# A change to a kernel

A Trainium2 kernel in raw Bass. Each change is traced through the code before it is run; then its result is given, and at the end why.

## The inputs

From the reference program:

~~~python
kernel_name = 'mk_dlrm_tower_d1_rec_r8_702ea5'
~~~

The reference program's inputs, by name, type and shape:

~~~text
r_dense_x: float32 [2048, 128]
ids: int32 [2048, 26]
tbl_0: float32 [1250, 128]
tbl_1: float32 [12500, 128]
tbl_2: float32 [1250, 128]
tbl_3: float32 [125000, 128]
tbl_4: float32 [1250, 128]
tbl_5: float32 [1250, 128]
tbl_6: float32 [1000, 128]
tbl_7: float32 [1000, 128]
tbl_8: float32 [12500, 128]
tbl_9: float32 [1000, 128]
tbl_10: float32 [1000, 128]
tbl_11: float32 [1000, 128]
tbl_12: float32 [1000, 128]
tbl_13: float32 [1250, 128]
tbl_14: float32 [12500, 128]
tbl_15: float32 [1000, 128]
tbl_16: float32 [1000, 128]
tbl_17: float32 [12500, 128]
tbl_18: float32 [12500, 128]
tbl_19: float32 [1000, 128]
tbl_20: float32 [12500, 128]
tbl_21: float32 [1250, 128]
tbl_22: float32 [1000, 128]
tbl_23: float32 [1250, 128]
tbl_24: float32 [1250, 128]
tbl_25: float32 [12500, 128]
W_top1: float32 [479, 512]
b_top1: float32 [512]
W_top2: float32 [512, 256]
b_top2: float32 [256]
W_top3: float32 [256, 1]
~~~

## The kernel

This version passes the check below.

~~~python
from contextlib import ExitStack
import concourse.bass as bass
from concourse import mybir
F32 = mybir.dt.float32
I32 = mybir.dt.int32
ALU = mybir.AluOpType
ACT = mybir.ActivationFunctionType
B, D, F = 2048, 128, 26
NF = F + 1
H1, H2 = 512, 256
P = 128
SLOT = 32
TILE = P
PAIR = 2 * TILE
STEPS = B // PAIR
S4 = P // SLOT
GROUPS = TILE // S4
QF = 4
QUADS = (NF + QF - 1) // QF
JB = 7
JS = S4 * JB
SETG = 8
SETS = GROUPS // SETG
BANKG = 4
N1, N2 = H1 // P, H2 // P
EVEN = {0: 0, 1: 4, 2: 7}
def quads_before(u, parity):
    return (QUADS * u + 1 - parity) // 2
def tower_kernel(nc, x, ids, tables, w1_pairs, w1_dense, w2, w3, b1, b2, out):
    ctx = ExitStack()
    with ctx:
        sb = lambda name, shape, dt=F32: ctx.enter_context(nc.sbuf_tensor(name, shape, dt))
        ps = lambda name, shape: ctx.enter_context(nc.psum_tensor(name, shape, F32))
        sem = lambda name: ctx.enter_context(nc.semaphore(name))
        ident = sb("ident", [P, P])
        w1z_sb = sb("w1z_sb", [P, JB, H1])
        w1x_sb = sb("w1x_sb", [P, H1])
        w2_sb = sb("w2_sb", [P, N1, H2])
        w3_sb = sb("w3_sb", [P, N2])
        b1_sb = sb("b1_sb", [P, N1])
        b2_sb = sb("b2_sb", [P, N2])
        idx = [sb(f"idx{u}", [P, F], I32) for u in range(2)]
        rows = [sb(f"rows{u}", [P, NF, D]) for u in range(2)]
        emb = [sb(f"emb{u}", [P, TILE, SLOT]) for u in range(2)]
        xT = sb("xT", [P, 2, S4, GROUPS])
        gram = [sb(f"gram{u}", [P, JS, GROUPS]) for u in range(2)]
        z = sb("z", [P, 2 * S4, JB, GROUPS])
        h1 = sb("h1", [P, N1, PAIR])
        h2 = sb("h2", [P, N2, PAIR])
        y_sb = sb("y_sb", [1, B])
        ps_t = [ps(f"ps_t{i}", [P, QF, TILE]) for i in range(2)]
        ps_g = [ps(f"ps_g{i}", [P, 2, 512]) for i in range(2)]
        ps_m = [ps(f"ps_m{i}", [P, 2, PAIR]) for i in range(2)]
        ident_made = sem("ident_made")
        weights_in = sem("weights_in")
        slots_zeroed = sem("slots_zeroed")
        room_seen = sem("room_seen")
        idx_in = [sem(f"idx_in{u}") for u in range(2)]
        x_in = [sem(f"x_in{u}") for u in range(2)]
        rows_in = [[sem(f"rows_in{u}_{k}") for k in range(QUADS)] for u in range(2)]
        quad_transposed = sem("quad_transposed")
        quad_moved = [sem("even_quad_moved"), sem("odd_quad_moved")]
        set_done = sem("set_done")
        set_moved = [sem("set_moved_dve"), sem("set_moved_act")]
        gram_spread = [sem(f"gram_spread{u}") for u in range(2)]
        w1_done = sem("w1_done")
        h1_made = sem("h1_made")
        w2_done = sem("w2_done")
        h2_made = sem("h2_made")
        w3_done = sem("w3_done")
        y_made = sem("y_made")
        y_out = sem("y_out")
        block = ctx.enter_context(nc.Block())
        x_t = x.rearrange("(t p) d -> t p d", p=TILE)
        ids_t = ids.rearrange("(t p) f -> t p f", p=TILE)
        out_row = out.rearrange("b o -> o b")
        quad_fields = [list(range(k * QF, min(NF, (k + 1) * QF))) for k in range(QUADS)]
        SPREADS = 16 * S4 * S4
        @block.gpsimd
        def _(pool):
            nc.gpsimd.memset(ident[:], 0.0).then_inc(ident_made, 1)
            pool.wait_ge(ident_made, 1)
            nc.gpsimd.affine_select(out=ident[:], in_=ident[:], compare_op=ALU.not_equal, fill=1.0, base=0,
                                    pattern=[[-1, P]], channel_multiplier=1).then_inc(ident_made, 1)
            def gather(t, first):
                for u in range(2):
                    pool.wait_ge(idx_in[u], 16 * t + 16)
                    for k in range(QUADS):
                        if not first:
                            pool.wait_ge(quad_transposed, 2 * QUADS * t - 2 * QUADS + QUADS * u + k + 1)
                            pool.sem_inc(room_seen, 1)
                        for f in quad_fields[k]:
                            if f < F:
                                pool.indirect_dma_start(
                                    out=rows[u][:, f, :], out_offset=None, in_=tables[f],
                                    in_offset=bass.IndirectOffsetOnAxis(ap=idx[u][:, f:f + 1], axis=0),
                                ).then_inc(rows_in[u][k], 16)
            gather(0, True)
            with pool.Fori(1, STEPS) as t:
                gather(t, False)
        @block.sync
        def _(sp):
            def load(t, u, first):
                if not first:
                    last = 16 * sum(f < F for f in quad_fields[-1])
                    sp.wait_ge(rows_in[u][QUADS - 1], last * t)
                sp.dma_start(idx[u][:], ids_t[2 * t + u]).then_inc(idx_in[u], 16)
                if not first:
                    sp.wait_ge(quad_transposed, 2 * QUADS * t - QUADS * (1 - u))
                sp.dma_start(rows[u][:, F, :], x_t[2 * t + u]).then_inc(x_in[u], 16)
            def spread(t, u, first):
                if not first and u == 0:
                    sp.wait_ge(w1_done, 2 * t)
                for e in range(2):
                    sp.wait_ge(set_moved[e], 2 * SETS * t + SETS * (u + 1))
                for s in range(S4):
                    for q in range(S4):
                        sp.dma_start(z[SLOT * q:SLOT * (q + 1), S4 * u + s, :, :],
                                     gram[u][SLOT * s:SLOT * (s + 1), JB * q:JB * (q + 1), :]
                                     ).then_inc(gram_spread[u], 16)
            def step(t, first, last):
                for u in range(2):
                    if not last:
                        load(t + 1, u, False)
                    spread(t, u, first)
            load(0, 0, True)
            load(0, 1, True)
            step(0, True, False)
            with sp.Fori(1, STEPS - 1) as t:
                step(t, False, False)
            step(STEPS - 1, False, True)
            sp.wait_ge(y_made, STEPS + 1)
            sp.dma_start(out_row, y_sb[:]).then_inc(y_out, 16)
            sp.wait_ge(y_out, 16)
        def move_quad(eng_wait, copy, t, u, k, first):
            m = QUADS * u + k
            eng_wait(quad_transposed, 2 * QUADS * t + m + 1)
            if k < 2:
                if not first:
                    eng_wait(set_done, 2 * SETS * t - 2 * SETS + SETS * (u + 1))
            n = len(quad_fields[k])
            dst = emb[u][:, :, k * QF:k * QF + n].rearrange("p b f -> p f b")
            if k == QUADS - 1:
                copy(xT[:, u], ps_t[m % 2][:, n - 1, :].rearrange("p (g s) -> p s g", s=S4))
            copy(dst, ps_t[m % 2][:, 0:n, :]).then_inc(quad_moved[m % 2], 1)
        def move_sets(eng_wait, copy, t, u, members, e, first):
            for c in range(SETS):
                eng_wait(set_done, 2 * SETS * t + SETS * u + c + 1)
                if c == 0 and not first:
                    eng_wait(gram_spread[u], SPREADS * t)
                for s in members:
                    for b in range(2):
                        src = ps_g[c % 2][SLOT * s:SLOT * (s + 1), b, 0:BANKG * S4 * NF].rearrange(
                            "p (g s j) -> p s j g", s=S4, j=NF)[:, s]
                        g0 = SETG * c + BANKG * b
                        last = copy(gram[u][SLOT * s:SLOT * (s + 1), 0:NF, g0:g0 + BANKG], src)
                last.then_inc(set_moved[e], 1)
        @block.vector
        def _(dve):
            nc.vector.memset(y_sb[:], 0.0).then_inc(y_made, 1)
            for u in range(2):
                nc.vector.memset(emb[u][:, :, NF:SLOT], 0.0)
                nc.vector.memset(gram[u][:, NF:JS, :], 0.0).then_inc(slots_zeroed, 1)
            def step(t, first):
                for u in range(2):
                    for k in range(QUADS):
                        if (QUADS * u + k) % 2 == 0:
                            move_quad(dve.wait_ge, nc.vector.tensor_copy, t, u, k, first)
                    move_sets(dve.wait_ge, nc.vector.tensor_copy, t, u, (0, 1), 0, first)
                    if u == 0 and not first:
                        finish(t - 1)
            def finish(t):
                dve.wait_ge(w3_done, t + 1)
                nc.vector.tensor_copy(y_sb[:, bass.ts(t, PAIR)].rearrange("o (u g s) -> o u s g", u=2, s=S4),
                                      ps_m[1][0:1, 0, :].rearrange("o (u s g) -> o u s g", u=2, s=S4)).then_inc(y_made, 1)
            step(0, True)
            with dve.Fori(1, STEPS) as t:
                step(t, False)
            finish(STEPS - 1)
        @block.scalar
        def _(act):
            for dst, src in ((b1_sb[:], b1), (b2_sb[:], b2), (w3_sb[:], w3), (w1z_sb[:], w1_pairs), (w1x_sb[:], w1_dense),
                             (w2_sb[:], w2)):
                act.dma_start(dst, src).then_inc(weights_in, 16)
            def layers(t):
                for n in range(N1):
                    act.wait_ge(w1_done, 2 * t + n // 2 + 1)
                    nc.scalar.activation(h1[:, n, :], ps_m[n // 2][:, n % 2, :], ACT.Relu,
                                         bias=b1_sb[:, n:n + 1]).then_inc(h1_made, 1)
            def layer2(t):
                act.wait_ge(w2_done, t + 1)
                for n in range(N2):
                    nc.scalar.activation(h2[:, n, :], ps_m[0][:, n, :], ACT.Relu,
                                         bias=b2_sb[:, n:n + 1]).then_inc(h2_made, 1)
            def step(t, first):
                for u in range(2):
                    for k in range(QUADS):
                        if u == 0 and k == QUADS - 1 and not first:
                            layers(t - 1)
                        if (QUADS * u + k) % 2 == 1:
                            move_quad(act.wait_ge, nc.scalar.copy, t, u, k, first)
                    move_sets(act.wait_ge, nc.scalar.copy, t, u, (2, 3), 1, first)
                    if u == 0 and not first:
                        layer2(t - 1)
            step(0, True)
            act.wait_ge(weights_in, 96)
            with act.Fori(1, STEPS) as t:
                step(t, False)
            layers(STEPS - 1)
            layer2(STEPS - 1)
        @block.tensor
        def _(pe):
            def transposes(t, u, k, first):
                m = QUADS * u + k
                if m >= 2 or not first:
                    pe.wait_ge(quad_moved[m % 2], QUADS * t + m // 2)
                pe.wait_ge(rows_in[u][k], 16 * sum(f < F for f in quad_fields[k]) * (t + 1))
                if k == QUADS - 1:
                    pe.wait_ge(x_in[u], 16 * t + 16)
                for i, f in enumerate(quad_fields[k]):
                    last = nc.tensor.transpose(ps_t[m % 2][:, i, :], rows[u][:, f, :], ident[:])
                last.then_inc(quad_transposed, 1)
            def products(t, u, first):
                for e in range(2):
                    pe.wait_ge(quad_moved[e], QUADS * t + quads_before(u + 1, e))
                for c in range(SETS):
                    if c >= 2 or u == 1 or not first:
                        for e in range(2):
                            pe.wait_ge(set_moved[e], 2 * SETS * t + SETS * u + c - 1)
                    for i in range(SETG):
                        g = SETG * c + i
                        o = (i % BANKG) * S4 * NF
                        last = nc.tensor.matmul(ps_g[c % 2][:, i // BANKG, o:o + S4 * NF],
                                                emb[u][:, S4 * g:S4 * (g + 1), :].rearrange("p s f -> p (s f)"),
                                                emb[u][:, S4 * g:S4 * (g + 1), 0:NF], start=True, stop=True)
                    last.then_inc(set_done, 1)
            def layer1(t):
                for u in range(2):
                    pe.wait_ge(gram_spread[u], SPREADS * t + SPREADS)
                for n in range(N1):
                    if n == N1 // 2:
                        pe.wait_ge(y_made, t + 1)
                    to, cols = ps_m[n // 2][:, n % 2, :], slice(P * n, P * (n + 1))
                    for jj in range(JB):
                        nc.tensor.matmul(to, w1z_sb[:, jj, cols], z[:, :, jj, :], start=jj == 0, stop=False)
                    last = nc.tensor.matmul(to, w1x_sb[:, cols], xT[:].rearrange("p u s g -> p (u s g)"), start=False, stop=True)
                    if n % 2:
                        last.then_inc(w1_done, 1)
            def layer2(t):
                for n in range(N2):
                    for c in range(N1):
                        if n == 0:
                            pe.wait_ge(h1_made, N1 * t + N1)
                        last = nc.tensor.matmul(ps_m[0][:, n, :], w2_sb[:, c, P * n:P * (n + 1)], h1[:, c, :],
                                                start=c == 0, stop=c == N1 - 1)
                last.then_inc(w2_done, 1)
            def layer3(t):
                pe.wait_ge(h2_made, N2 * t + N2)
                for n in range(N2):
                    last = nc.tensor.matmul(ps_m[1][0:1, 0, :], w3_sb[:, n:n + 1], h2[:, n, :], start=n == 0, stop=n == N2 - 1)
                last.then_inc(w3_done, 1)
            def step(t, first):
                for u in range(2):
                    for k in range(QUADS):
                        if u == 0 and k == QUADS - 1 and not first:
                            layer1(t - 1)
                        transposes(t, u, k, first)
                    products(t, u, first)
                    if u == 0 and not first:
                        layer2(t - 1)
                        layer3(t - 1)
            pe.wait_ge(ident_made, 2)
            pe.wait_ge(slots_zeroed, 2)
            pe.wait_ge(weights_in, 96)
            step(0, True)
            with pe.Fori(1, STEPS) as t:
                step(t, False)
            layer1(STEPS - 1)
            layer2(STEPS - 1)
            layer3(STEPS - 1)
def kernel(**inputs):
    import numpy as np
    import concourse.bacc as bacc
    from concourse.bass_utils import run_bass_kernel_spmd
    arrays = {name: np.ascontiguousarray(a) for name, a in inputs.items()}
    w1 = arrays.pop("W_top1")
    pairs = NF * (NF - 1) // 2
    i, j = np.triu_indices(NF, k=1)
    laid = np.zeros((S4, SLOT, JB, H1), w1.dtype)
    laid[j // JB, i, j % JB] = w1[:pairs]
    arrays["w1_pairs"] = laid.reshape(P, JB, H1)
    arrays["w1_dense"] = np.ascontiguousarray(w1[pairs:])
    arrays["w2"] = np.ascontiguousarray(arrays.pop("W_top2").reshape(N1, P, H2).transpose(1, 0, 2))
    arrays["w3"] = np.ascontiguousarray(arrays.pop("W_top3").reshape(N2, P).T)
    arrays["b1"] = np.ascontiguousarray(arrays.pop("b_top1").reshape(N1, P).T)
    arrays["b2"] = np.ascontiguousarray(arrays.pop("b_top2").reshape(N2, P).T)
    nc = bacc.Bacc("TRN2", target_bir_lowering=False, num_devices=1)
    ap = {name: nc.dram_tensor(name, a.shape, mybir.dt.from_np(a.dtype), kind="ExternalInput").ap()
          for name, a in arrays.items()}
    out = nc.dram_tensor("y", (B, 1), F32, kind="ExternalOutput").ap()
    tower_kernel(nc, ap["r_dense_x"], ap["ids"], [ap[f"tbl_{f}"] for f in range(F)], ap["w1_pairs"], ap["w1_dense"],
                 ap["w2"], ap["w3"], ap["b1"], ap["b2"], out)
    return run_bass_kernel_spmd(nc, [arrays], core_ids=[0]).results[0]["y"]
~~~

## The check

Each version is built for the chip and then run in the instruction-level simulator with its race detector on. The run must end, and the outputs must be finite and agree with the reference within bounds. A version can fail by a data race, a semaphore race, a deadlock, NaN or inf, wrong values, a read of memory that it has not written, or a refusal by the build. The simulator fills memory that was never written with NaN and refuses most reads of bytes that still belong to an earlier tile.

## Change 1, to the kernel above

~~~diff
--- before.py
+++ after.py
@@ -2,6 +2,7 @@
 import concourse.bass as bass
 from concourse import mybir
 F32 = mybir.dt.float32
+F32R = mybir.dt.float32r
 I32 = mybir.dt.int32
 ALU = mybir.AluOpType
 ACT = mybir.ActivationFunctionType
@@ -15,73 +16,138 @@
 STEPS = B // PAIR
 S4 = P // SLOT
 GROUPS = TILE // S4
-QF = 4
-QUADS = (NF + QF - 1) // QF
 JB = 7
 JS = S4 * JB
-SETG = 8
+GW = 256
+SETG = 4
 SETS = GROUPS // SETG
-BANKG = 4
 N1, N2 = H1 // P, H2 // P
-EVEN = {0: 0, 1: 4, 2: 7}
-def quads_before(u, parity):
-    return (QUADS * u + 1 - parity) // 2
-def tower_kernel(nc, x, ids, tables, w1_pairs, w1_dense, w2, w3, b1, b2, out):
+OH_FIELDS = (6, 7, 9, 10, 11, 12, 15)
+OH_ROWS = 1000
+KT = 8
+OH_P = OH_ROWS // KT
+KH = KT // 2
+NOH = len(OH_FIELDS)
+HALVES = 2 * NOH
+ITEMS = [list(range(i, min(NOH, i + 2))) for i in range(0, NOH, 2)]
+NI = len(ITEMS)
+GATHERED = tuple(f for f in range(F) if f not in OH_FIELDS)
+NG = len(GATHERED)
+XS = NG
+OS = NG + 1
+SLOT_OF = GATHERED + (F,) + OH_FIELDS
+QF = 4
+QUADS = (NG + 1) // QF
+assert QUADS * QF == NG + 1 and NI % 2 == 0
+def tower_kernel(nc, x, ids, ids_oh, gathered, oh_tables, w1_pairs, w1_dense, w2, w3, b1, b2, out):
     ctx = ExitStack()
     with ctx:
         sb = lambda name, shape, dt=F32: ctx.enter_context(nc.sbuf_tensor(name, shape, dt))
         ps = lambda name, shape: ctx.enter_context(nc.psum_tensor(name, shape, F32))
         sem = lambda name: ctx.enter_context(nc.semaphore(name))
         ident = sb("ident", [P, P])
-        w1z_sb = sb("w1z_sb", [P, JB, H1])
-        w1x_sb = sb("w1x_sb", [P, H1])
-        w2_sb = sb("w2_sb", [P, N1, H2])
+        row_of = sb("row_of", [P, KT], I32)
+        tab = sb("tab", [P, NOH, 2, KT, D], F32R)
+        w1_sb = sb("w1_sb", [P, 2, JB + 1, H1], F32R)
+        w2_sb = sb("w2_sb", [P, 2, N1, H2], F32R)
         w3_sb = sb("w3_sb", [P, N2])
         b1_sb = sb("b1_sb", [P, N1])
         b2_sb = sb("b2_sb", [P, N2])
         idx = [sb(f"idx{u}", [P, F], I32) for u in range(2)]
-        rows = [sb(f"rows{u}", [P, NF, D]) for u in range(2)]
-        emb = [sb(f"emb{u}", [P, TILE, SLOT]) for u in range(2)]
-        xT = sb("xT", [P, 2, S4, GROUPS])
+        rows = [sb(f"rows{u}", [P, NG + 1, D]) for u in range(2)]
+        ids_b = sb("ids_b", [P, NOH, PAIR], I32)
+        onehot = [sb(f"onehot{r}", [P, KH, PAIR], F32R) for r in range(2)]
+        emb = sb("emb", [P, GROUPS, 2, S4, SLOT], F32R)
+        emb_oh = sb("emb_oh", [P, NOH, TILE])
+        xz = sb("xz", [P, 2, 2, S4, GROUPS], F32R)
         gram = [sb(f"gram{u}", [P, JS, GROUPS]) for u in range(2)]
-        z = sb("z", [P, 2 * S4, JB, GROUPS])
+        zh = sb("zh", [P, 2 * S4, JB, GROUPS], F32R)
+        zl = sb("zl", [P, 2 * S4, JB, GROUPS], F32R)
         h1 = sb("h1", [P, N1, PAIR])
+        h1h = sb("h1h", [P, N1, PAIR], F32R)
+        h1l = sb("h1l", [P, N1, PAIR], F32R)
         h2 = sb("h2", [P, N2, PAIR])
-        y_sb = sb("y_sb", [1, B])
+        y_sb = sb("y_sb", [P, 2 * STEPS])
+        y_rows = sb("y_rows", [2 * STEPS, TILE])
         ps_t = [ps(f"ps_t{i}", [P, QF, TILE]) for i in range(2)]
-        ps_g = [ps(f"ps_g{i}", [P, 2, 512]) for i in range(2)]
+        ps_g = [ps(f"ps_g{i}", [P, SETG, GW]) for i in range(2)]
         ps_m = [ps(f"ps_m{i}", [P, 2, PAIR]) for i in range(2)]
-        ident_made = sem("ident_made")
-        weights_in = sem("weights_in")
-        slots_zeroed = sem("slots_zeroed")
+        consts_made = sem("consts_made")
+        small_in = sem("small_in")
+        chunk_in = [sem(f"chunk_in{r}") for r in range(4)]
+        chunk_h = sem("chunk_h")
+        chunk_l = sem("chunk_l")
+        pads_zeroed = sem("pads_zeroed")
         room_seen = sem("room_seen")
         idx_in = [sem(f"idx_in{u}") for u in range(2)]
+        ids_in = sem("ids_in")
         x_in = [sem(f"x_in{u}") for u in range(2)]
         rows_in = [[sem(f"rows_in{u}_{k}") for k in range(QUADS)] for u in range(2)]
+        onehot_made = sem("onehot_made")
+        onehot_used = sem("onehot_used")
+        item_h = sem("item_h")
+        item_l = sem("item_l")
+        held_h = sem("held_h")
+        held_l = sem("held_l")
         quad_transposed = sem("quad_transposed")
-        quad_moved = [sem("even_quad_moved"), sem("odd_quad_moved")]
+        quad_h = sem("quad_h")
+        quad_l = sem("quad_l")
+        x_kept = sem("x_kept")
         set_done = sem("set_done")
-        set_moved = [sem("set_moved_dve"), sem("set_moved_act")]
+        set_h = sem("set_h")
+        set_moved = sem("set_moved")
         gram_spread = [sem(f"gram_spread{u}") for u in range(2)]
+        z_h = sem("z_h")
+        z_l = sem("z_l")
         w1_done = sem("w1_done")
-        h1_made = sem("h1_made")
+        h1_h = sem("h1_h")
+        h1_l = sem("h1_l")
         w2_done = sem("w2_done")
         h2_made = sem("h2_made")
         w3_done = sem("w3_done")
         y_made = sem("y_made")
+        y_turned = sem("y_turned")
         y_out = sem("y_out")
         block = ctx.enter_context(nc.Block())
+        f32 = lambda ap: ap.bitcast(F32)
         x_t = x.rearrange("(t p) d -> t p d", p=TILE)
         ids_t = ids.rearrange("(t p) f -> t p f", p=TILE)
-        out_row = out.rearrange("b o -> o b")
-        quad_fields = [list(range(k * QF, min(NF, (k + 1) * QF))) for k in range(QUADS)]
+        quad_slots = [range(k * QF, (k + 1) * QF) for k in range(QUADS)]
         SPREADS = 16 * S4 * S4
+        ROWS_IN = [16 * sum(v < NG for v in quad_slots[k]) for k in range(QUADS)]
+        ORDER = [w for k in range(max(NI, QUADS)) for w in
+                 ([("item", k)] if k < NI else []) + ([("quad", k)] if k < QUADS else [])]
+        item_fills = [2 * ITEMS[i][-1] + 2 for i in range(NI)]
+        chunks = []
+        for n in range(NOH):
+            rows_of = oh_tables[n].rearrange("(p k) d -> p k d", k=KT)
+            for a in range(2):
+                ks = slice(KH * a, KH * (a + 1))
+                chunks.append((rows_of[:, ks, :], OH_P, tab[0:OH_P, n, 0, ks, :], tab[0:OH_P, n, 1, ks, :]))
+        TAB_CHUNKS = len(chunks)
+        for jj in range(JB + 1):
+            src = w1_pairs[:, jj, :] if jj < JB else w1_dense
+            chunks.append((src, P, w1_sb[:, 0, jj, :], w1_sb[:, 1, jj, :]))
+        for a in range(2):
+            cs = slice(a * N1 // 2, (a + 1) * N1 // 2)
+            chunks.append((w2[:, cs, :], P, w2_sb[:, 0, cs, :], w2_sb[:, 1, cs, :]))
+        flat = [t[:].rearrange("p a b -> p (a b)") for t in (h1, gram[0], gram[1])]
+        stages = [flat[0][:, 0:512], flat[0][:, 512:1024], flat[1][:, 0:512], flat[2][:, 0:512]]
+        def staged(c):
+            src, parts, hi, _ = chunks[c]
+            at = stages[c % 4][0:parts, :]
+            return at if len(hi.shape) == 2 else at.rearrange("p (a b) -> p a b", a=hi.shape[1])
+        def by_vector(part, slots):
+            return emb[:, :, part, :, slots.start:slots.stop].rearrange("p g s f -> p f g s")
+        def grouped(ap):
+            return ap.rearrange("p f (g s) -> p f g s", s=S4)
         @block.gpsimd
         def _(pool):
-            nc.gpsimd.memset(ident[:], 0.0).then_inc(ident_made, 1)
-            pool.wait_ge(ident_made, 1)
+            nc.gpsimd.memset(ident[:], 0.0).then_inc(consts_made, 1)
+            pool.wait_ge(consts_made, 1)
             nc.gpsimd.affine_select(out=ident[:], in_=ident[:], compare_op=ALU.not_equal, fill=1.0, base=0,
-                                    pattern=[[-1, P]], channel_multiplier=1).then_inc(ident_made, 1)
+                                    pattern=[[-1, P]], channel_multiplier=1).then_inc(consts_made, 1)
+            nc.gpsimd.iota(row_of[:], pattern=[[1, KT]], base=0, channel_multiplier=KT).then_inc(consts_made, 1)
             def gather(t, first):
                 for u in range(2):
                     pool.wait_ge(idx_in[u], 16 * t + 16)
@@ -89,10 +155,11 @@
                         if not first:
                             pool.wait_ge(quad_transposed, 2 * QUADS * t - 2 * QUADS + QUADS * u + k + 1)
                             pool.sem_inc(room_seen, 1)
-                        for f in quad_fields[k]:
-                            if f < F:
+                        for v in quad_slots[k]:
+                            if v < NG:
+                                f = GATHERED[v]
                                 pool.indirect_dma_start(
-                                    out=rows[u][:, f, :], out_offset=None, in_=tables[f],
+                                    out=rows[u][:, v, :], out_offset=None, in_=gathered[v],
                                     in_offset=bass.IndirectOffsetOnAxis(ap=idx[u][:, f:f + 1], axis=0),
                                 ).then_inc(rows_in[u][k], 16)
             gather(0, True)
@@ -102,192 +169,321 @@
         def _(sp):
             def load(t, u, first):
                 if not first:
-                    last = 16 * sum(f < F for f in quad_fields[-1])
-                    sp.wait_ge(rows_in[u][QUADS - 1], last * t)
+                    sp.wait_ge(rows_in[u][QUADS - 1], ROWS_IN[-1] * t)
                 sp.dma_start(idx[u][:], ids_t[2 * t + u]).then_inc(idx_in[u], 16)
                 if not first:
                     sp.wait_ge(quad_transposed, 2 * QUADS * t - QUADS * (1 - u))
-                sp.dma_start(rows[u][:, F, :], x_t[2 * t + u]).then_inc(x_in[u], 16)
+                sp.dma_start(rows[u][:, XS, :], x_t[2 * t + u]).then_inc(x_in[u], 16)
+            def load_ids(t, first):
+                if not first:
+                    sp.wait_ge(onehot_made, HALVES * t)
+                sp.dma_start(ids_b[:], ids_oh[:, bass.ts(t, PAIR)].partition_broadcast(P)).then_inc(ids_in, 16)
             def spread(t, u, first):
                 if not first and u == 0:
                     sp.wait_ge(w1_done, 2 * t)
-                for e in range(2):
-                    sp.wait_ge(set_moved[e], 2 * SETS * t + SETS * (u + 1))
+                sp.wait_ge(set_moved, 2 * SETS * t + SETS * (u + 1))
                 for s in range(S4):
                     for q in range(S4):
-                        sp.dma_start(z[SLOT * q:SLOT * (q + 1), S4 * u + s, :, :],
-                                     gram[u][SLOT * s:SLOT * (s + 1), JB * q:JB * (q + 1), :]
-                                     ).then_inc(gram_spread[u], 16)
+                        sp.dma_start(f32(zl[SLOT * q:SLOT * (q + 1), S4 * u + s, :, :]),
+                                     gram[u][SLOT * s:SLOT * (s + 1), JB * q:JB * (q + 1), :]).then_inc(gram_spread[u], 16)
             def step(t, first, last):
-                for u in range(2):
-                    if not last:
-                        load(t + 1, u, False)
-                    spread(t, u, first)
+                if not last:
+                    load(t + 1, 0, False)
+                    load_ids(t + 1, False)
+                spread(t, 0, first)
+                if not last:
+                    load(t + 1, 1, False)
+                spread(t, 1, first)
             load(0, 0, True)
             load(0, 1, True)
+            load_ids(0, True)
+            for c, (src, _, _, _) in enumerate(chunks):
+                if c >= 4:
+                    sp.wait_ge(chunk_l, c - 3)
+                sp.dma_start(staged(c), src).then_inc(chunk_in[c % 4], 16)
             step(0, True, False)
             with sp.Fori(1, STEPS - 1) as t:
                 step(t, False, False)
             step(STEPS - 1, False, True)
             sp.wait_ge(y_made, STEPS + 1)
-            sp.dma_start(out_row, y_sb[:]).then_inc(y_out, 16)
+            sp.dma_start(out.rearrange("(t p) o -> t (p o)", p=TILE), y_rows[:]).then_inc(y_out, 16)
             sp.wait_ge(y_out, 16)
-        def move_quad(eng_wait, copy, t, u, k, first):
-            m = QUADS * u + k
-            eng_wait(quad_transposed, 2 * QUADS * t + m + 1)
-            if k < 2:
-                if not first:
-                    eng_wait(set_done, 2 * SETS * t - 2 * SETS + SETS * (u + 1))
-            n = len(quad_fields[k])
-            dst = emb[u][:, :, k * QF:k * QF + n].rearrange("p b f -> p f b")
-            if k == QUADS - 1:
-                copy(xT[:, u], ps_t[m % 2][:, n - 1, :].rearrange("p (g s) -> p s g", s=S4))
-            copy(dst, ps_t[m % 2][:, 0:n, :]).then_inc(quad_moved[m % 2], 1)
-        def move_sets(eng_wait, copy, t, u, members, e, first):
-            for c in range(SETS):
-                eng_wait(set_done, 2 * SETS * t + SETS * u + c + 1)
-                if c == 0 and not first:
-                    eng_wait(gram_spread[u], SPREADS * t)
-                for s in members:
-                    for b in range(2):
-                        src = ps_g[c % 2][SLOT * s:SLOT * (s + 1), b, 0:BANKG * S4 * NF].rearrange(
-                            "p (g s j) -> p s j g", s=S4, j=NF)[:, s]
-                        g0 = SETG * c + BANKG * b
-                        last = copy(gram[u][SLOT * s:SLOT * (s + 1), 0:NF, g0:g0 + BANKG], src)
-                last.then_inc(set_moved[e], 1)
+        @block.scalar
+        def _(act):
+            for dst, src in ((b1_sb, b1), (b2_sb, b2), (w3_sb, w3)):
+                act.dma_start(dst[:], src).then_inc(small_in, 16)
+            for c, (_, _, hi, _) in enumerate(chunks):
+                act.wait_ge(chunk_in[c % 4], 16 * (c // 4 + 1))
+                nc.scalar.copy(hi, staged(c)).then_inc(chunk_h, 1)
+            act.wait_ge(chunk_l, len(chunks))
+            act.wait_ge(small_in, 48)
+            def item(t, i):
+                act.wait_ge(onehot_used, HALVES * t + item_fills[i])
+                a, n = ITEMS[i][0], len(ITEMS[i])
+                nc.scalar.copy(emb_oh[:, a:a + n, :], ps_m[i % 2][:, 0:n, TILE:PAIR])
+                nc.scalar.copy(by_vector(0, slice(OS + a, OS + a + n)),
+                               grouped(ps_m[i % 2][:, 0:n, 0:TILE])).then_inc(item_h, 1)
+            def quad(t, u, k):
+                m = QUADS * u + k
+                act.wait_ge(quad_transposed, 2 * QUADS * t + m + 1)
+                nc.scalar.copy(by_vector(0, slice(QF * k, QF * (k + 1))), grouped(ps_t[m % 2][:])).then_inc(quad_h, 1)
+            def move_sets(t, u, first):
+                for c in range(SETS):
+                    act.wait_ge(set_done, 2 * SETS * t + SETS * u + c + 1)
+                    if c == 0 and not first:
+                        act.wait_ge(gram_spread[u], SPREADS * t)
+                    for s in range(S4):
+                        ss = slice(SLOT * s, SLOT * (s + 1))
+                        last = nc.scalar.activation(
+                            gram[u][ss, 0:NF, SETG * c:SETG * (c + 1)].rearrange("p j g -> p g j"),
+                            ps_g[c % 2][ss, :, JS * s:JS * s + NF], ACT.Copy, scale=0.5)
+                    last.then_inc(set_h, 1)
+            def split_z(t, u):
+                act.wait_ge(gram_spread[u], SPREADS * t + SPREADS)
+                us = slice(S4 * u, S4 * (u + 1))
+                nc.scalar.copy(zh[:, us], f32(zl[:, us])).then_inc(z_h, 1)
+            def layer1(t):
+                for n in range(N1):
+                    act.wait_ge(w1_done, 2 * t + n // 2 + 1)
+                    for to in (h1, h1h):
+                        last = nc.scalar.activation(to[:, n, :], ps_m[n // 2][:, n % 2, :], ACT.Relu,
+                                                    bias=b1_sb[:, n:n + 1])
+                    last.then_inc(h1_h, 1)
+            def layer2(t):
+                act.wait_ge(w2_done, t + 1)
+                for n in range(N2):
+                    last = nc.scalar.activation(h2[:, n, :], ps_m[0][:, n, :], ACT.Relu, bias=b2_sb[:, n:n + 1])
+                last.then_inc(h2_made, 1)
+            def step(t, first):
+                if not first:
+                    act.wait_ge(set_done, 2 * SETS * t)
+                    act.wait_ge(x_kept, 2 * t)
+                    act.wait_ge(held_l, t)
+                for what, k in ORDER:
+                    item(t, k) if what == "item" else quad(t, 0, k)
+                if not first:
+                    split_z(t - 1, 1)
+                    layer1(t - 1)
+                move_sets(t, 0, first)
+                if not first:
+                    layer2(t - 1)
+                act.wait_ge(x_kept, 2 * t + 1)
+                nc.scalar.copy(by_vector(0, slice(OS, NF)), grouped(emb_oh[:])).then_inc(held_h, 1)
+                for k in range(QUADS):
+                    quad(t, 1, k)
+                move_sets(t, 1, first)
+                split_z(t, 0)
+            step(0, True)
+            with act.Fori(1, STEPS) as t:
+                step(t, False)
+            split_z(STEPS - 1, 1)
+            layer1(STEPS - 1)
+            layer2(STEPS - 1)
         @block.vector
         def _(dve):
-            nc.vector.memset(y_sb[:], 0.0).then_inc(y_made, 1)
+            nc.vector.memset(f32(emb[:, :, :, :, NF:SLOT].rearrange("p g h s f -> p (g h s) f")), 0.0)
+            for c, (_, _, hi, lo) in enumerate(chunks):
+                dve.wait_ge(chunk_h, c + 1)
+                nc.vector.tensor_tensor(lo, staged(c), f32(hi), ALU.subtract).then_inc(chunk_l, 1)
             for u in range(2):
-                nc.vector.memset(emb[u][:, :, NF:SLOT], 0.0)
-                nc.vector.memset(gram[u][:, NF:JS, :], 0.0).then_inc(slots_zeroed, 1)
+                nc.vector.memset(gram[u][:, NF:JS, :], 0.0).then_inc(pads_zeroed, 1)
+            dve.wait_ge(consts_made, 3)
+            def fill(t, h, first):
+                n, a = h // 2, h % 2
+                if h == 0:
+                    dve.wait_ge(ids_in, 16 * t + 16)
+                if h >= 2 or not first:
+                    dve.wait_ge(onehot_used, HALVES * t + h - 1)
+                for k in range(KH):
+                    last = nc.vector.tensor_scalar(onehot[h % 2][0:OH_P, k, :], ids_b[0:OH_P, n, :],
+                                                   row_of[0:OH_P, KH * a + k:KH * a + k + 1], None, ALU.is_equal)
+                last.then_inc(onehot_made, 1)
+            def item(t, i):
+                dve.wait_ge(item_h, NI * t + i + 1)
+                a, n = ITEMS[i][0], len(ITEMS[i])
+                slots = slice(OS + a, OS + a + n)
+                nc.vector.tensor_tensor(by_vector(1, slots), grouped(ps_m[i % 2][:, 0:n, 0:TILE]),
+                                        f32(by_vector(0, slots)), ALU.subtract).then_inc(item_l, 1)
+            def quad(t, u, k):
+                m = QUADS * u + k
+                slots = slice(QF * k, QF * (k + 1))
+                dve.wait_ge(quad_h, 2 * QUADS * t + m + 1)
+                nc.vector.tensor_tensor(by_vector(1, slots), grouped(ps_t[m % 2][:]), f32(by_vector(0, slots)),
+                                        ALU.subtract).then_inc(quad_l, 1)
+            def keep_x(t, u, first):
+                dve.wait_ge(quad_l, 2 * QUADS * t + QUADS * (u + 1))
+                if u == 0 and not first:
+                    dve.wait_ge(w1_done, 2 * t)
+                nc.vector.tensor_copy(xz[:, :, u].rearrange("p h s g -> p g h s"),
+                                      f32(emb[:, :, :, :, XS])).then_inc(x_kept, 1)
+            def move_sets(t, u):
+                for c in range(SETS):
+                    dve.wait_ge(set_h, 2 * SETS * t + SETS * u + c + 1)
+                    for s in range(S4):
+                        ss = slice(SLOT * s, SLOT * (s + 1))
+                        to = gram[u][ss, 0:NF, SETG * c:SETG * (c + 1)].rearrange("p j g -> p g j")
+                        last = nc.vector.tensor_tensor(to, ps_g[c % 2][ss, :, JS * (S4 + s):JS * (S4 + s) + NF], to, ALU.add)
+                    last.then_inc(set_moved, 1)
+            def split_z(t, u):
+                dve.wait_ge(z_h, 2 * t + u + 1)
+                us = slice(S4 * u, S4 * (u + 1))
+                nc.vector.tensor_tensor(zl[:, us], f32(zl[:, us]), f32(zh[:, us]), ALU.subtract).then_inc(z_l, 1)
+            def layer1(t):
+                for n in range(N1):
+                    dve.wait_ge(h1_h, N1 * t + n + 1)
+                    nc.vector.tensor_tensor(h1l[:, n, :], h1[:, n, :], f32(h1h[:, n, :]), ALU.subtract).then_inc(h1_l, 1)
+            def keep_y(t):
+                dve.wait_ge(w3_done, t + 1)
+                nc.vector.tensor_copy(y_sb[:, bass.ts(t, 2)], ps_m[1][:, 0, 0:2]).then_inc(y_made, 1)
             def step(t, first):
-                for u in range(2):
-                    for k in range(QUADS):
-                        if (QUADS * u + k) % 2 == 0:
-                            move_quad(dve.wait_ge, nc.vector.tensor_copy, t, u, k, first)
-                    move_sets(dve.wait_ge, nc.vector.tensor_copy, t, u, (0, 1), 0, first)
-                    if u == 0 and not first:
-                        finish(t - 1)
-            def finish(t):
-                dve.wait_ge(w3_done, t + 1)
-                nc.vector.tensor_copy(y_sb[:, bass.ts(t, PAIR)].rearrange("o (u g s) -> o u s g", u=2, s=S4),
-                                      ps_m[1][0:1, 0, :].rearrange("o (u s g) -> o u s g", u=2, s=S4)).then_inc(y_made, 1)
+                filled = 0
+                for what, k in ORDER:
+                    if what == "item":
+                        until = min(HALVES, item_fills[k] + 2)
+                        for h in range(filled, until):
+                            fill(t, h, first)
+                        filled = until
+                        item(t, k)
+                    else:
+                        quad(t, 0, k)
+                if not first:
+                    split_z(t - 1, 1)
+                    layer1(t - 1)
+                keep_x(t, 0, first)
+                move_sets(t, 0)
+                dve.wait_ge(held_h, t + 1)
+                nc.vector.tensor_tensor(by_vector(1, slice(OS, NF)), grouped(emb_oh[:]),
+                                        f32(by_vector(0, slice(OS, NF))), ALU.subtract).then_inc(held_l, 1)
+                for k in range(QUADS):
+                    quad(t, 1, k)
+                keep_x(t, 1, first)
+                if not first:
+                    keep_y(t - 1)
+                move_sets(t, 1)
+                split_z(t, 0)
             step(0, True)
             with dve.Fori(1, STEPS) as t:
                 step(t, False)
-            finish(STEPS - 1)
-        @block.scalar
-        def _(act):
-            for dst, src in ((b1_sb[:], b1), (b2_sb[:], b2), (w3_sb[:], w3), (w1z_sb[:], w1_pairs), (w1x_sb[:], w1_dense),
-                             (w2_sb[:], w2)):
-                act.dma_start(dst, src).then_inc(weights_in, 16)
-            def layers(t):
-                for n in range(N1):
-                    act.wait_ge(w1_done, 2 * t + n // 2 + 1)
-                    nc.scalar.activation(h1[:, n, :], ps_m[n // 2][:, n % 2, :], ACT.Relu,
-                                         bias=b1_sb[:, n:n + 1]).then_inc(h1_made, 1)
-            def layer2(t):
-                act.wait_ge(w2_done, t + 1)
-                for n in range(N2):
-                    nc.scalar.activation(h2[:, n, :], ps_m[0][:, n, :], ACT.Relu,
-                                         bias=b2_sb[:, n:n + 1]).then_inc(h2_made, 1)
-            def step(t, first):
-                for u in range(2):
-                    for k in range(QUADS):
-                        if u == 0 and k == QUADS - 1 and not first:
-                            layers(t - 1)
-                        if (QUADS * u + k) % 2 == 1:
-                            move_quad(act.wait_ge, nc.scalar.copy, t, u, k, first)
-                    move_sets(act.wait_ge, nc.scalar.copy, t, u, (2, 3), 1, first)
-                    if u == 0 and not first:
-                        layer2(t - 1)
-            step(0, True)
-            act.wait_ge(weights_in, 96)
-            with act.Fori(1, STEPS) as t:
-                step(t, False)
-            layers(STEPS - 1)
-            layer2(STEPS - 1)
+            split_z(STEPS - 1, 1)
+            layer1(STEPS - 1)
+            keep_y(STEPS - 1)
+            dve.wait_ge(y_turned, 1)
+            nc.vector.tensor_copy(y_rows[:].rearrange("t (g s) -> t s g", s=S4),
+                                  ps_t[0][0:2 * STEPS, 0, :].rearrange("t (s g) -> t s g", s=S4)).then_inc(y_made, 1)
         @block.tensor
         def _(pe):
-            def transposes(t, u, k, first):
+            def item(t, i, first):
+                if i >= 2:
+                    pe.wait_ge(item_l, NI * t + i - 1)
+                for n, tb in enumerate(ITEMS[i]):
+                    for a in range(2):
+                        h = 2 * tb + a
+                        pe.wait_ge(onehot_made, HALVES * t + h + 1)
+                        for k in range(KH):
+                            for part in range(2):
+                                last = nc.tensor.matmul(ps_m[i % 2][:, n, :], tab[0:OH_P, tb, part, KH * a + k, :],
+                                                        onehot[h % 2][0:OH_P, k, :],
+                                                        start=(a, k, part) == (0, 0, 0), stop=(a, k, part) == (1, KH - 1, 1))
+                        last.then_inc(onehot_used, 1)
+            def quad(t, u, k, first):
                 m = QUADS * u + k
                 if m >= 2 or not first:
-                    pe.wait_ge(quad_moved[m % 2], QUADS * t + m // 2)
-                pe.wait_ge(rows_in[u][k], 16 * sum(f < F for f in quad_fields[k]) * (t + 1))
-                if k == QUADS - 1:
+                    pe.wait_ge(quad_l, 2 * QUADS * t + m - 1)
+                pe.wait_ge(rows_in[u][k], ROWS_IN[k] * t + ROWS_IN[k])
+                if XS in quad_slots[k]:
                     pe.wait_ge(x_in[u], 16 * t + 16)
-                for i, f in enumerate(quad_fields[k]):
-                    last = nc.tensor.transpose(ps_t[m % 2][:, i, :], rows[u][:, f, :], ident[:])
+                for i, v in enumerate(quad_slots[k]):
+                    last = nc.tensor.transpose(ps_t[m % 2][:, i, :], rows[u][:, v, :], ident[:])
                 last.then_inc(quad_transposed, 1)
             def products(t, u, first):
-                for e in range(2):
-                    pe.wait_ge(quad_moved[e], QUADS * t + quads_before(u + 1, e))
+                pe.wait_ge(quad_l, 2 * QUADS * t + QUADS * (u + 1))
+                if u == 0:
+                    pe.wait_ge(item_l, NI * t + NI)
+                else:
+                    pe.wait_ge(held_l, t + 1)
                 for c in range(SETS):
                     if c >= 2 or u == 1 or not first:
-                        for e in range(2):
-                            pe.wait_ge(set_moved[e], 2 * SETS * t + SETS * u + c - 1)
+                        pe.wait_ge(set_moved, 2 * SETS * t + SETS * u + c - 1)
                     for i in range(SETG):
                         g = SETG * c + i
-                        o = (i % BANKG) * S4 * NF
-                        last = nc.tensor.matmul(ps_g[c % 2][:, i // BANKG, o:o + S4 * NF],
-                                                emb[u][:, S4 * g:S4 * (g + 1), :].rearrange("p s f -> p (s f)"),
-                                                emb[u][:, S4 * g:S4 * (g + 1), 0:NF], start=True, stop=True)
+                        last = nc.tensor.matmul(ps_g[c % 2][:, i, 0:2 * S4 * JS],
+                                                emb[:, g, 0].rearrange("p s f -> p (s f)"),
+                                                emb[:, g, :, :, 0:JS].rearrange("p h s f -> p (h s) f"),
+                                                start=True, stop=True)
                     last.then_inc(set_done, 1)
+            def three(to, w, cols, blocks):
+                terms = [(w[:, wp, b, cols], v[vp]) for wp, vp in ((0, 0), (0, 1), (1, 0)) for b, v in enumerate(blocks)]
+                for n, (lhs, rhs) in enumerate(terms):
+                    last = nc.tensor.matmul(to, lhs, rhs, start=n == 0, stop=n == len(terms) - 1)
+                return last
             def layer1(t):
-                for u in range(2):
-                    pe.wait_ge(gram_spread[u], SPREADS * t + SPREADS)
+                pe.wait_ge(z_l, 2 * t + 2)
+                pe.wait_ge(x_kept, 2 * t + 2)
+                blocks = [(zh[:, :, jj, :], zl[:, :, jj, :]) for jj in range(JB)]
+                blocks.append([xz[:, h].rearrange("p u s g -> p (u s g)") for h in range(2)])
                 for n in range(N1):
-                    if n == N1 // 2:
-                        pe.wait_ge(y_made, t + 1)
-                    to, cols = ps_m[n // 2][:, n % 2, :], slice(P * n, P * (n + 1))
-                    for jj in range(JB):
-                        nc.tensor.matmul(to, w1z_sb[:, jj, cols], z[:, :, jj, :], start=jj == 0, stop=False)
-                    last = nc.tensor.matmul(to, w1x_sb[:, cols], xT[:].rearrange("p u s g -> p (u s g)"), start=False, stop=True)
+                    last = three(ps_m[n // 2][:, n % 2, :], w1_sb, slice(P * n, P * (n + 1)), blocks)
                     if n % 2:
                         last.then_inc(w1_done, 1)
             def layer2(t):
+                pe.wait_ge(h1_l, N1 * t + N1)
                 for n in range(N2):
-                    for c in range(N1):
-                        if n == 0:
-                            pe.wait_ge(h1_made, N1 * t + N1)
-                        last = nc.tensor.matmul(ps_m[0][:, n, :], w2_sb[:, c, P * n:P * (n + 1)], h1[:, c, :],
-                                                start=c == 0, stop=c == N1 - 1)
+                    last = three(ps_m[0][:, n, :], w2_sb, slice(P * n, P * (n + 1)),
+                                 [(h1h[:, c, :], h1l[:, c, :]) for c in range(N1)])
                 last.then_inc(w2_done, 1)
             def layer3(t):
-                pe.wait_ge(h2_made, N2 * t + N2)
-                for n in range(N2):
-                    last = nc.tensor.matmul(ps_m[1][0:1, 0, :], w3_sb[:, n:n + 1], h2[:, n, :], start=n == 0, stop=n == N2 - 1)
+                pe.wait_ge(h2_made, t + 1)
+                for u in range(2):
+                    for n in range(N2):
+                        last = nc.tensor.matmul(ps_m[1][:, 0, u:u + 1], h2[:, n, TILE * u:TILE * (u + 1)],
+                                                w3_sb[:, n:n + 1], start=n == 0, stop=n == N2 - 1)
                 last.then_inc(w3_done, 1)
             def step(t, first):
-                for u in range(2):
-                    for k in range(QUADS):
-                        if u == 0 and k == QUADS - 1 and not first:
-                            layer1(t - 1)
-                        transposes(t, u, k, first)
-                    products(t, u, first)
-                    if u == 0 and not first:
-                        layer2(t - 1)
-                        layer3(t - 1)
-            pe.wait_ge(ident_made, 2)
-            pe.wait_ge(slots_zeroed, 2)
-            pe.wait_ge(weights_in, 96)
+                for what, k in ORDER:
+                    if what == "item":
+                        if k == 1 and not first:
+                            pe.wait_ge(quad_l, 2 * QUADS * t)
+                        item(t, k, first)
+                    else:
+                        quad(t, 0, k, first)
+                if not first:
+                    pe.wait_ge(item_l, NI * t + NI)
+                    layer1(t - 1)
+                products(t, 0, first)
+                if not first:
+                    layer2(t - 1)
+                for k in range(QUADS):
+                    quad(t, 1, k, first)
+                if not first:
+                    layer3(t - 1)
+                products(t, 1, first)
+            pe.wait_ge(consts_made, 3)
+            pe.wait_ge(pads_zeroed, 2)
+            pe.wait_ge(small_in, 48)
+            pe.wait_ge(chunk_l, len(chunks))
             step(0, True)
             with pe.Fori(1, STEPS) as t:
                 step(t, False)
             layer1(STEPS - 1)
             layer2(STEPS - 1)
             layer3(STEPS - 1)
+            pe.wait_ge(y_made, STEPS)
+            nc.tensor.transpose(ps_t[0][0:2 * STEPS, 0, :], y_sb[:], ident[:]).then_inc(y_turned, 1)
 def kernel(**inputs):
     import numpy as np
     import concourse.bacc as bacc
     from concourse.bass_utils import run_bass_kernel_spmd
     arrays = {name: np.ascontiguousarray(a) for name, a in inputs.items()}
+    arrays["ids_oh"] = np.ascontiguousarray(arrays["ids"][:, list(OH_FIELDS)].T)
     w1 = arrays.pop("W_top1")
     pairs = NF * (NF - 1) // 2
-    i, j = np.triu_indices(NF, k=1)
+    row = np.zeros((NF, NF), np.int64)
+    a, b = np.triu_indices(NF, k=1)
+    row[a, b] = row[b, a] = np.arange(pairs)
+    i, j = np.nonzero(~np.eye(NF, dtype=bool))
+    vec = np.array(SLOT_OF)
     laid = np.zeros((S4, SLOT, JB, H1), w1.dtype)
-    laid[j // JB, i, j % JB] = w1[:pairs]
+    laid[j // JB, i, j % JB] = w1[row[vec[i], vec[j]]]
     arrays["w1_pairs"] = laid.reshape(P, JB, H1)
     arrays["w1_dense"] = np.ascontiguousarray(w1[pairs:])
     arrays["w2"] = np.ascontiguousarray(arrays.pop("W_top2").reshape(N1, P, H2).transpose(1, 0, 2))
@@ -298,6 +494,7 @@
     ap = {name: nc.dram_tensor(name, a.shape, mybir.dt.from_np(a.dtype), kind="ExternalInput").ap()
           for name, a in arrays.items()}
     out = nc.dram_tensor("y", (B, 1), F32, kind="ExternalOutput").ap()
-    tower_kernel(nc, ap["r_dense_x"], ap["ids"], [ap[f"tbl_{f}"] for f in range(F)], ap["w1_pairs"], ap["w1_dense"],
+    tower_kernel(nc, ap["r_dense_x"], ap["ids"], ap["ids_oh"], [ap[f"tbl_{f}"] for f in GATHERED],
+                 [ap[f"tbl_{f}"] for f in OH_FIELDS], ap["w1_pairs"], ap["w1_dense"],
                  ap["w2"], ap["w3"], ap["b1"], ap["b2"], out)
     return run_bass_kernel_spmd(nc, [arrays], core_ids=[0]).results[0]["y"]
~~~

### Trace

1. Hunks in order.
 - Constants: 19 gathered fields, 7 one-hot fields, `SETG=4`, `SETS=8`, `QUADS=5`, `NI=4`, `HALVES=14`.
 - Allocation: F32R high/low pairs, one `emb` in place of two, `zh`/`zl`, and new `ps_g`, `y_sb` and `y_rows` shapes.
 - Semaphores: `quad_h/l`, `item_h/l`, `held_h/l`, `set_h`, `set_moved`, `z_h/l`, `h1_h/l`, `x_kept`, `onehot_*`, `chunk_*`.
 - GpSimd: adds an iota and shortens the gather.
 - Sync: adds `load_ids` and chunk staging, and spreads into `zl`.
 - Scalar makes high parts and Vector makes low parts. TensorE runs `item`, `quad`, wide `products`, three-term layers and a final transpose.
 - Host: both triangles of `laid`, plus `ids_oh`.

2. Space per partition. `tab` 57344, `w1_sb` 32768, `w2_sb` 8192, `rows` 20480, `ids_b` 7168, `onehot` 8192, `emb` 32768, `emb_oh` 3584, `xz` 2048, `gram` 7168, `zh`+`zl` 14336, `h1`+`h1h`+`h1l` 12288, `h2` 2048, ident 512, `y_rows` 512, `idx` 208, `y_sb` 64, small ones 64. The sum is 209744 bytes. The Trainium skill gives about 208 KiB usable, so about 3,000 bytes remain. PSUM: `ps_t` 2 banks, `ps_g` 4096 bytes each for 4 banks, `ps_m` 2 banks, making all 8.

3. Startup chunks. Chunk c uses stage c%4. SP waits `chunk_l` ≥ c-3, so chunk c-4 has been read by both engines. For c=4 the wait is 1, and Scalar waits `chunk_in[0]` ≥ 32. There are 14+8+2=24 chunks. The stages lie in `h1` and in gram columns 0:512, while the pad memset starts at flat column 864. Scalar and PE wait for `chunk_l` = 24 before other use. The table view `(p k) d` puts row 8p+k at partition p, matching the iota with multiplier 8.

4. One-hot ring and possible deadlock. Fill h waits `onehot_used` ≥ 14t+h-1, which frees fill h-2. Vector runs fills 0..5 before `item(0)`; can fill 5 proceed? It needs 4 uses, all from PE's item 0, which waits only for fills 0..3. Fills 6..9 need uses up to 8, from item 1, which needs fills 4..7; PE reaches it after quad 0. Fills 10..13 need uses up to 12, from item 2, which waits `item_l` ≥ 1, already given by Vector. Item 3 waits for 2. The chain advances.

5. `ps_m` between items and layers. Scalar waits for fills 4, 8, 12, 14, so the whole item is finished before it reads. Vector waits `item_h`; PE item i waits `item_l` for i-2. At step t, is `keep_y(t-2)`, the Vector read of `ps_m[1]` made in step t-1, finished before item 1 writes? The line `pe.wait_ge(quad_l, 2 * QUADS * t)` names an increment issued before `keep_y`, so it does not prove that. But PE passed `products(t-1, 1)` with c=7, waiting `set_moved` ≥ 16(t-1)+8+6, from Vector work after `keep_y`. VectorE is strict FIFO by the Trainium skill's PSUM page, so that read is ordered. Item 0 reuses `ps_m[0]` after `h2_made`, waited for in layer 3. `layer1` waits for every `item_l`; `layer2` waits for every `h1_l`.

6. `ps_t` and `ps_g`. PE quad m waits `quad_l` ≥ 10t+m-1, freeing quad m-2; at t=1, m=0 the wait is 9, through quad 8 of the same parity. Product set c waits `set_moved` through c-2, and Vector reads only after `set_h`. Different banks hold the other slot, so no two engines share a live bank. Two 224-column groups share a bank, but each closes at once, so the second `start` cannot damage an open sum.

7. The single `emb`. Can u=1 data overwrite operands still in use? Scalar reaches the held copy after all eight `set_done` of u=0 and after `x_kept` ≥ 2t+1. Vector's low-part reads and `keep_x(t, 0)` precede that increment. At the next step Scalar waits `set_done` 16t, `x_kept` 2t and `held_l` t, covering PE reads, XS reads and the held pass. Scalar's own reading of `emb_oh` is ordered through `item_h`, Vector and `x_kept`. Pads 27..31 of both parts are zeroed before `pads_zeroed`.

8. `zl`, `xz` and cross-step waiting. Spread u=0 waits `w1_done` ≥ 2t, so the previous layer 1 has consumed `zl`; `keep_x` for u=0 has the same wait. SP's `load(t+1, 0)` needs only step t's u=0 transposes, and `load_ids` only its fills, both before SP is needed for `spread(t, 0)`. `spread(t-1, 1)` needs work that ended in step t-1, so `split_z(t-1, 1)` in step t is supplied. PE waits `z_l` ≥ 2t+2 and `x_kept` ≥ 2t+2 in `layer1(t)`. The engine orders (ORDER, split, layer 1, sets, layer 2, u=1) agree without a cycle.

9. Values. Stationary `emb` high gives hi·hi at column `JS*s` and hi·lo at `JS*(4+s)`. Gram holds half of hi·hi plus hi_i·lo_j; `laid` fills both (i,j) and (j,i), so the sum is hi·hi+hi·lo+lo·hi. Diagonal and pad weights are zero. The lo·lo term dropped is small. Columns (u,s,g) agree among `zh`, `xz` and `h2`.

10. Output. Layer 3 writes [128,1] for each u; `keep_y` stores columns 2t and 2t+1, filling all 16 by t=7. PE waits `y_made` ≥ 8, transposes to 16 partitions, and Vector reorders (s g) into (g s). SP waits 9.

11. Operand legality. `by_vector` has three free dimensions, matching the three 3-D patterns the Trainium skill gives for the tensor-tensor layout. The int32 pointer scalar is readable at its own dtype by the VectorE page, and ids below 1000 are exact. The moving count 224 fits a bank. Does any low-precision operand lack a rounding producer? `zl` is written raw by DMA but rewritten through F32R before PE; the only raw bytes PE reads are the zero pads of `emb`. The Trainium skill does not say how a builder treats that memset view.

12. Weighing. No ordering fault appears. The riskiest access is PE's rewrite of `ps_m[1]` after `keep_y`, closed by the `set_moved` wait in `products`. Residual risk is an F32R or integer-scalar rule of the builder. The forecast is a pass.

Verdict before the run: it passes the check (chance of passing: 81 in 100).

### Result

The version passed the check.

## Why change 1 passed

A near version failed with a data race:

~~~text
PsumBankConflict: PSUM bank conflict (core 0): Activation READ(ps_m0) and the earlier PE WRITE(ps_m0) both use PSUM bank 6, partitions 0-31, and nothing orders them: the earlier instruction is PE instruction #390 and engine Activation is only synchronized with PE instructions through #372.
Prior Instruction I-2122 :  PE Matmult out=[dt.float32@ps_m0_set+256:[[512, 128], [1, 256]]] in=[dt.float32r@zh_set+32:[[1792, 128], [224, 8], [1, 32]], dt.float32r@w1_sb_set+4736:[[8192, 128], [1, 128]]] start_tensor_calc=False stop_tensor_calc=False tile_size=(128, 128) tile_position=(0, 0) 
[cut]
~~~

From that version to this one:

~~~diff
--- before.py
+++ after.py
@@ -181,5 +181,5 @@
             def spread(t, u, first):
                 if not first and u == 0:
-                    sp.wait_ge(w1_done, N1 * t)
+                    sp.wait_ge(w1_done, 2 * t)
                 sp.wait_ge(set_moved, 2 * SETS * t + SETS * (u + 1))
                 for s in range(S4):
@@ -245,5 +245,5 @@
             def layer1(t):
                 for n in range(N1):
-                    act.wait_ge(w1_done, N1 * t + n + 1)
+                    act.wait_ge(w1_done, 2 * t + n // 2 + 1)
                     for to in (h1, h1h):
                         last = nc.scalar.activation(to[:, n, :], ps_m[n // 2][:, n % 2, :], ACT.Relu,
@@ -314,5 +314,5 @@
                 dve.wait_ge(quad_l, 2 * QUADS * t + QUADS * (u + 1))
                 if u == 0 and not first:
-                    dve.wait_ge(w1_done, N1 * t)
+                    dve.wait_ge(w1_done, 2 * t)
                 nc.vector.tensor_copy(xz[:, :, u].rearrange("p h s g -> p g h s"),
                                       f32(emb[:, :, :, :, XS])).then_inc(x_kept, 1)
@@ -423,5 +423,7 @@
                 blocks.append([xz[:, h].rearrange("p u s g -> p (u s g)") for h in range(2)])
                 for n in range(N1):
-                    three(ps_m[n // 2][:, n % 2, :], w1_sb, slice(P * n, P * (n + 1)), blocks).then_inc(w1_done, 1)
+                    last = three(ps_m[n // 2][:, n % 2, :], w1_sb, slice(P * n, P * (n + 1)), blocks)
+                    if n % 2:
+                        last.then_inc(w1_done, 1)
             def layer2(t):
                 pe.wait_ge(h1_l, N1 * t + N1)
~~~

The change could most easily have broken where layer 1's two halves share a PSUM bank. `ps_m[n // 2][:, n % 2, :]` puts n=0 and n=1 in one bank: 2 × 256 fp32 are 2048 bytes. PE writes the second half while Scalar could already be reading the first.

The line that keeps it right is `if n % 2:` before `last.then_inc(w1_done, 1)`: PE signals only after both halves of a bank are written. Scalar's `act.wait_ge(w1_done, 2 * t + n // 2 + 1)` matches: n=0 and n=1 wait for 2t+1, n=2 and n=3 for 2t+2. The waits in `spread` and `keep_x` use `2 * t`, two increments per step.

The near version incremented after every n and waited `N1 * t + n + 1`. Scalar's n=0 read could then start while PE wrote n=1. The message shows this: an Activation READ of `ps_m0` against a PE write at `ps_m0_set+256`, the second half, with `zh` and `w1_sb`, both in bank 6, partitions 0-31. The columns differ, but the bank is the unit. The message states that rule, and the PSUM page gives it for the chip: two engines on one bank and quadrant collide even at disjoint columns.

The trace in hindsight. The forecast was right, but the trace passed over the deciding place: step 5 covers `ps_m` between items and layers, and step 6 the banks of `ps_t` and `ps_g`; no step checks that `w1_done` comes once per two n inside layer 1. Step 8 uses `w1_done` ≥ 2t without deriving it.

Step 2 holds on a recount: its listed items add to 209744, which leaves about 3,000 bytes of about 208 KiB.

Step 11 left open how the builder takes the raw zero pads in `emb`, and step 12 the F32R and integer-scalar operands; the pass settles these for the build and simulator only.

To carry over. When a matmul stage puts two outputs in one PSUM bank and another engine reads them, check that the semaphore value the reader waits for is reached only after the last write to that bank, and that every wait uses the same count per step.
